# A change to a kernel

A Trainium2 kernel in raw Bass. Each change is traced through the code before it is run; then its result is given, and at the end why.

## The inputs

From the reference program:

~~~python
kernel_name = 'mk_seq_preln_d1_jaxref_r4_292138'
_drawn_inputs = setup_inputs
def setup_inputs(seed: int=0):
    np.random.seed(seed)
    _w = jnp.asarray
    def _L0_attn_setup():
        import jax, jax.numpy as jnp
        import numpy as np
        DIM = 256
        N_HEADS = 16
        HEAD_DIM = DIM // N_HEADS
        D_LATENT = 64
        B, T = (1, 1024)
        key = jax.random.key(seed)
        ks = jax.random.split(key, 6)
        s = 0.02
        return {'x': jax.random.normal(ks[0], (B, T, DIM), dtype=jnp.float32), 'W_DKV': jax.random.normal(ks[1], (DIM, D_LATENT), dtype=jnp.float32) * s, 'W_UK': jax.random.normal(ks[2], (D_LATENT, DIM), dtype=jnp.float32) * s, 'W_UV': jax.random.normal(ks[3], (D_LATENT, DIM), dtype=jnp.float32) * s, 'W_UQ': jax.random.normal(ks[4], (DIM, DIM), dtype=jnp.float32) * s, 'W_O': jax.random.normal(ks[5], (DIM, DIM), dtype=jnp.float32) * s}
    _L0_attn_in = _L0_attn_setup()
    def _L0_ffn_setup():
        import jax, jax.numpy as jnp
        import numpy as np
        D_MODEL = 256
        D_FF = 512
        NUM_EXPERTS = 8
        TOP_K = 2
        BATCH, SEQ = (2, 512)
        key = jax.random.key(seed)
        ks = jax.random.split(key, 5)
        s = 0.02
        x = jax.random.normal(ks[0], (BATCH, SEQ, D_MODEL), jnp.float32)
        Wr = jax.random.normal(ks[1], (D_MODEL, NUM_EXPERTS), jnp.float32) * s
        temp = jnp.ones((1,), jnp.float32)
        W1 = jax.random.normal(ks[2], (NUM_EXPERTS, D_MODEL, 2 * D_FF), jnp.float32) * s
        b1 = jnp.zeros((NUM_EXPERTS, 2 * D_FF), jnp.float32)
        W2 = jax.random.normal(ks[3], (NUM_EXPERTS, D_FF, D_MODEL), jnp.float32) * s
        b2 = jnp.zeros((NUM_EXPERTS, D_MODEL), jnp.float32)
        return {'x': x, 'Wr': Wr, 'temp': temp, 'W1': W1, 'b1': b1, 'W2': W2, 'b2': b2}
    _L0_ffn_in = _L0_ffn_setup()
    _d = {'L0_attn_x': _L0_attn_in['x'], 'L0_attn_W_DKV': _L0_attn_in['W_DKV'], 'L0_attn_W_UK': _L0_attn_in['W_UK'], 'L0_attn_W_UV': _L0_attn_in['W_UV'], 'L0_attn_W_UQ': _L0_attn_in['W_UQ'], 'L0_attn_W_O': _L0_attn_in['W_O'], 'L0_ffn_Wr': _L0_ffn_in['Wr'], 'L0_ffn_temp': _L0_ffn_in['temp'], 'L0_ffn_W1': _L0_ffn_in['W1'], 'L0_ffn_b1': _L0_ffn_in['b1'], 'L0_ffn_W2': _L0_ffn_in['W2'], 'L0_ffn_b2': _L0_ffn_in['b2']}
    _x0 = _d['L0_attn_x']
    _d['L0_attn_x'] = jax.random.normal(jax.random.fold_in(jax.random.key(seed), 1), (4, 1024, 256), dtype=_x0.dtype)
    del _x0
    return _d
def setup_inputs(seed=0):
    import zlib
    import numpy as np
    out = dict(_drawn_inputs(seed))
    spreads = {'L0_ffn_b1': (0.0, 0.8), 'L0_ffn_b2': (0.0, 0.8)}
    factors = {'L0_attn_W_DKV': 8.0,
     'L0_attn_W_UK': 8.0,
     'L0_attn_W_UV': 8.0,
     'L0_attn_W_UQ': 8.0,
     'L0_attn_W_O': 8.0,
     'L0_ffn_W1': 3.029,
     'L0_ffn_W2': 3.007}
    for name, (base, spread) in spreads.items():
        noise = np.random.default_rng([zlib.crc32(name.encode()), seed]).standard_normal(out[name].shape)
        drawn = base * np.exp(spread * noise) if base else spread * noise
        out[name] = jnp.asarray(drawn.astype(out[name].dtype))
    for name, factor in factors.items():
        out[name] = (out[name] * factor).astype(out[name].dtype)
    return out
~~~

## The kernel

This version passes the check below. Parts that the changes do not touch are left out, as marked.

~~~python
from contextlib import ExitStack
import concourse.bass as bass
from concourse import mybir
F32 = mybir.dt.float32
F32R = mybir.dt.float32r
BF16 = mybir.dt.bfloat16
I32 = mybir.dt.int32
ALU = mybir.AluOpType
ACT = mybir.ActivationFunctionType
AX = mybir.AxisListType
P = 128
BATCH, SEQ, D = 4, 1024, 256
NTOK = BATCH * SEQ
DC = D // P
LAT = 64
HEADS, HD = 16, 16
QUAD = 4
NQUAD = BATCH * HEADS // QUAD
CHUNK = 512
NCHUNK = NTOK // CHUNK
TPC = CHUNK // P
QT = SEQ // P
EPS = 1e-5
SCALE = HD ** -0.5
EXPERTS, TOP, FF = 8, 2, 512
FC = FF // P
PARTS = 2
ROW_TILE = 64
STACK = 3 * HD
# ... lines 30 to 33 left out
HALF = 512
PER_HALF = HALF // P
UNITS = QT + PER_HALF
PROB_BLOCKS = [(0, 0), (1, 0), (2, 0), (3, 0), (0, 1), (1, 1), (2, 1), (3, 1), (4, 1), (5, 1), (6, 1), (7, 1)]
MAX_BLOCKS = [(1, 0), (2, 0), (3, 0), (4, 0), (0, 0), (5, 0), (4, 1), (6, 0), (5, 1), (6, 1), (7, 0), (7, 1)]
# ... lines 39 to 41 left out
    j, half = PROB_BLOCKS[u]
    first = max(0, j * P - half * HALF)
    return j, half, first, HALF - first, j >= half * PER_HALF
def max_unit(u):
    i, half = MAX_BLOCKS[u]
# ... lines 47 to 59 left out
RING = 4
NM, NS = 3, 3
NP = 16
LEAD = UNITS + 4
LAG = 2
TURN = 2
TOTAL = NQUAD * UNITS
PER_QUAD = UNITS * QUAD
# ... lines 68 to 74 stand in the diff
GROUP_END = [max(k for k, group in enumerate(GROUP_OF) if group == n) for n in range(9)]
# ... lines 76 to 86 stand in the diff
def at_chunk(step, first, count):
# ... lines 88 to 100 stand in the diff
        if at_chunk(step, 0, CHUNK_STEPS):
# ... lines 102 to 104 left out
        if at_route(step, ADD_AT, 2 * PAIRS) and at_route(step, ADD_AT, 2 * PAIRS)[1] % 2 == 0:
            b, k = at_route(step, ADD_AT, 2 * PAIRS)
            groups.append((step, ("add", b, k // 2)))
        if at_route(step, NORMAL_AT, PAIRS):
# ... lines 109 to 116 stand in the diff
SLOT_TILES = (TOP * NTOK + EXPERTS * (P - 1)) // P
# ... lines 118 to 123 left out
OUT_ROWS = NTOK + P
def fused_phase(nc, dram, x, w_dkv, w_uk, w_uv, w_uq, w_o, w_r, temp, w1, w2, out, arena, tables_of):
    BIG = 3.0e38
# ... lines 127 to 129 left out
    for step in range(TOTAL + TURN + 1):
# ... lines 131 to 135 left out
    aux_at = {group: k for k, (_, group) in enumerate(aux_groups())}
    with ExitStack() as ctx:
        def sb(name, shape, dt=F32):
            return ctx.enter_context(nc.sbuf_tensor(name, shape, dt))
        def ps(name, shape, dt=F32):
            return ctx.enter_context(nc.psum_tensor(name, shape, dt))
        def sem(name):
            return ctx.enter_context(nc.semaphore(name))
        def several(make, n, name, *rest):
            return [make(f"{name}{p}", *rest) for p in range(n)]
        q_st = [stacks[:, w, :, :] for w in range(RING)]
# ... lines 147 to 150 left out
        ident = sb("b_ident", [P, P])
# ... lines 152 to 156 left out
        max_rows = several(sb, 2, "b_max_rows", [PARTS * HT, P])
        ctx_out = several(sb, 2, "b_ctx_out", [P, SEQ])
# ... lines 159 to 173 left out
        part = several(sb, 2, "a_part", [P, PARTS, CHUNK], F32R)
        v_out = several(sb, 2, "a_v", [P, 2, D])
        wo = sb("c_wo", [P, DC, D])
        wr = sb("c_wr", [P, DC, EXPERTS])
        temp_in = sb("c_temp", [P, 1])
        inv_temp = sb("c_inv_temp", [P, 1])
        den_in = sb("c_den_in", [P, P])
        inv_den = sb("c_inv_den", [P, P])
        spread = sb("c_spread", [P, DC, SEQ])
# ... lines 183 to 191 left out
        first_row = sb("c_first_row", [P, BT, ROW])
        second_row = sb("c_second_row", [P, BT, ROW])
# ... lines 194 to 197 left out
        order = sb("r_order", tokens)
        logits = sb("r_logits", tokens)
        rank = sb("r_rank", tokens)
        second = sb("r_second", tokens)
        one_hot = several(sb, 2, "r_one_hot", tokens)
        picked = sb("r_picked", tokens)
        top = several(sb, 2, "r_top", [P, BT])
        key = sb("r_key", [P, BT])
        gap = sb("r_gap", [P, BT])
        power = sb("r_power", [P, BT])
        total = sb("r_total", [P, BT])
        slot_f = sb("r_slot_f", [P, BT])
        slot = several(sb, 2, "r_slot", [P, TOP, BT], I32)
# ... lines 211 to 216 stand in the diff
        scan_ones = sb("r_scan_ones", [P, EXPERTS * BT])
        running = sb("r_running", [P, EXPERTS, BT])
        at_slot = sb("r_at_slot", [P, EXPERTS, BT])
        count = sb("r_count", [P, EXPERTS])
        start = sb("r_start", [P, EXPERTS])
        base = sb("r_base", [P, EXPERTS])
        region = sb("r_region", [P, EXPERTS])
# ... lines 224 to 234 left out
        max_ps = several(ps, NM, "b_max_ps", [P, HALF])
        prob_ps = several(ps, NS, "b_prob_ps", [P, HALF])
# ... lines 237 to 248 stand in the diff
        zeroed = sem("a_zeroed")
# ... lines 250 to 278 left out
        aux_ps_ok = sem("x_aux_ps_ok")
        aux_copied = sem("x_aux_copied")
# ... lines 281 to 291 left out
        rows_ok = sem("b_rows_ok")
        rows_in = several(sem, RING, "b_rows_in")
# ... lines 294 to 298 left out
        ctx_st = several(sem, 2, "b_ctx_st")
        small_in = sem("c_small_in")
# ... lines 301 to 303 left out
        inv_den_ok = sem("c_inv_den_ok")
        inv_st = sem("c_inv_st")
        spread_in = sem("c_spread_in")
# ... lines 307 to 313 left out
        xn2_ok = sem("c_xn2_ok")
        copy_ok = sem("c_copy_ok")
        gap_ok = sem("r_gap_ok")
        power_ok = sem("r_power_ok")
        chosen_ok = sem("r_chosen_ok")
        route_chain = sem("r_route_chain")
        slot_ok = sem("r_slot_ok")
# ... lines 321 to 326 stand in the diff
        late_stats_ok = sem("l_stats_ok")
# ... lines 328 to 339 left out
        def _(sp):
# ... lines 341 to 365 left out
            def load_stack(g):
                b, w = divmod(g, RING)
                if g >= RING:
                    sp.wait_ge(prob_sc_ok, PER_QUAD * (g - RING + 1))
                c, first = divmod(w * QUAD, P // HD)
                if b == 0:
                    sp.wait_ge(start_part_st[c], 16 * 4)
                elif w == 0:
                    for p in range(2):
                        sp.wait_ge(part_st[p], 16 * 2 * DC * b)
                for stack, parts, runs in ((q_st[w], dram["q_parts"], Q_RUNS), (k_st[w], dram["k_parts"], K_RUNS)):
                    rows = parts[c].rearrange("g (r j s) n -> s (g r) j n", r=HD, s=2)
                    for s in range(2):
                        for to, start, n in runs:
                            to += s * ROW_TILE
                            sp.dma_start(stack[to:to + n * HD, :, :].bitcast(F32),
                                         rows[s][start:start + n * HD, first // 2:first // 2 + QUAD // 2,
                                                 b * SEQ:(b + 1) * SEQ]).then_inc(stack_ok[w], 16)
            def load_v(g):
# ... lines 385 to 390 left out
                if g:
# ... lines 392 to 418 stand in the diff
            def spread_den(b):
                sp.wait_ge(inv_den_ok, b + 1)
                if b:
                    sp.wait_ge(heads_ok, 2 * DC * b)
                sp.dma_start(dram["inv"][b * HEADS:(b + 1) * HEADS, :].rearrange("h (t n) -> (h t) n", n=P),
                             inv_den[:]).then_inc(inv_st, 16)
                sp.wait_ge(inv_st, 16 * (b + 1))
                for c in range(DC):
                    first = b * HEADS + c * (P // HD)
                    sp.dma_start(spread[:, c, :], dram["inv"][first:first + P // HD, :].unsqueeze(1).to_broadcast(
                        [P // HD, HD, SEQ])).then_inc(spread_in, 16)
            def load_x2(b):
                if b:
                    sp.wait_ge(xn2_ok, BT * b)
                    sp.wait_ge(x2_st, 16 * b)
                sp.dma_start(x2[:], x[b * SEQ:(b + 1) * SEQ, :].rearrange("(t p) d -> p t d", p=P)).then_inc(
                    x2_in, 16)
# ... lines 436 to 459 left out
            for n in range(4):
# ... lines 461 to 469 stand in the diff
                for j in range(2 * DC):
# ... lines 471 to 474 left out
                if s == UNITS:
                    sp.wait_ge(pad_row_ok, 1)
                    sp.dma_start(out[NTOK:OUT_ROWS, :], pad_row[:, 0:D]).then_inc(spare_st, 16)
# ... lines 478 to 488 stand in the diff
                g, u = divmod(s - LEAD - LAG - UNITS - 1, UNITS)
                if u == 0 and 0 <= g < NQUAD:
                    store_ctx(g)
# ... lines 492 to 507 stand in the diff
                sp.dma_start(w2_sb[:, e, :, :], w2[e].rearrange("(f p) n -> p f n", p=P)).then_inc(w_in[e], 16)
            sp.wait_ge(late_x2_ok, PAIRS)
            sp.dma_start(out[LATE * SEQ:BATCH * SEQ, :].rearrange("(t p) d -> p t d", p=P), x2[:]).then_inc(x2_st, 16)
# ... lines 511 to 517 left out
        def _(pool):
# ... lines 519 to 589 left out
            def second_weights(b):
                pool.wait_ge(slot_ok, TOP * b + 1)
                if b:
                    pool.wait_ge(second_in_slot, 16 * BT * b)
                nc.gpsimd.tensor_copy(second_row[:, :, ROW_W], second_weight[b % 2][:]).then_inc(second_ok, 1)
                nc.gpsimd.tensor_copy(second_row[:, :, ROW_ID].bitcast(I32), token_id[b % 2][:]).then_inc(second_ok, 1)
            def scatter(b, n):
                k, t = divmod(n, BT)
                row, done = (first_row, first_in_slot) if k == 0 else (second_row, second_in_slot)
                if n == 0:
                    pool.wait_ge(xn2_ok, BT * (b + 1))
# ... lines 601 to 615 stand in the diff
                    nc.gpsimd.tensor_copy(
                        wuq_rh[:, d, m * P:(m + 1) * P].rearrange("p (r h) -> p r h", r=HD),
                        wuq[:, d, m * P:(m + 1) * P].rearrange("p (h r) -> p r h", r=HD)).then_inc(w_order_ok, 1)
# ... lines 619 to 622 left out
            for c in range(2):
                tiles_of = slice(c * TPC, (c + 1) * TPC)
# ... lines 625 to 631 stand in the diff
                    pool.wait_ge(var_ok, chunk - 1)
# ... lines 633 to 638 left out
                for t in range(PAIRS):
                    if at_route(s, ADD_AT + 2 * t + 2):
                        residual(at_route(s, ADD_AT + 2 * t + 2)[0], t)
                if at_route(s, NORMAL_AT - 2):
# ... lines 643 to 652 stand in the diff
                unit = s - LEAD
# ... lines 654 to 663 left out
        def _(dve):
            done = {norm_chain: 0, norm2_chain: 0, route_chain: 0}
            def then(ins, on):
                done[on] += 1
                ins.then_inc(on, 1)
                dve.wait_ge(on, done[on])
            def wide(ap, n=EXPERTS):
                return ap.unsqueeze(2).to_broadcast([P, ap.shape[1], n])
# ... lines 672 to 712 left out
            def invert(b):
                dve.wait_ge(den_in_ok, 16 * (b + 1))
                if b:
                    dve.wait_ge(inv_st, 16 * b)
                nc.vector.reciprocal(inv_den[:], den_in[:]).then_inc(inv_den_ok, 1)
# ... lines 718 to 749 left out
            def start_rest(n):
                dve.wait_ge(start_hi_ok, n + 1)
                nc.vector.tensor_tensor(start_part[n][:, 1, :].bitcast(F32R), start_ps[(6 + n) % 8][:],
                                        start_part[n][:, 0, :], ALU.subtract).then_inc(start_lo_ok, 1)
            def late_heads(k):
# ... lines 755 to 764 stand in the diff
                dve.wait_ge(late_proj_ok, t + 1)
# ... lines 766 to 783 left out
            def batch_norm(b):
# ... lines 785 to 832 stand in the diff
                    nc.vector.tensor_copy(slot[b % 2][:, k, :], slot_f[:]).then_inc(slot_ok, 1)
# ... lines 834 to 868 left out
            nc.vector.tensor_copy(start_ckvT[:, CHUNK:2 * CHUNK], start_ps[5][0:LAT, :]).then_inc(start_ckvT_ok[1], 1)
# ... lines 870 to 878 stand in the diff
                    combine(NQUAD - 1, s - TOTAL)
                if at_chunk(s, -7, 1):
                    chunk_norm(at_chunk(s, -7, 1)[0])
                if at_chunk(s, -3, 2):
# ... lines 883 to 890 stand in the diff
                if at_route(s, NORMAL_AT - 3):
                    batch_norm(at_route(s, NORMAL_AT - 3)[0])
                if at_route(s, NORMAL_AT - 1, 2):
# ... lines 894 to 906 stand in the diff
            for t in range(PAIRS):
# ... lines 908 to 910 left out
            for t in range(BT):
# ... lines 912 to 921 stand in the diff
# ... lines 922 to 945 left out
            def normal_copied(b, t):
                act.wait_ge(aux_ps_ok, aux_at["normal", b, t] + 1)
# ... lines 948 to 962 stand in the diff
                act.wait_ge(rows_ps_ok, g + 1)
# ... lines 964 to 969 stand in the diff
# ... lines 970 to 973 left out
            def aux_copies(s):
                if at_chunk(s, 0, CHUNK_STEPS) and at_chunk(s, 0, CHUNK_STEPS)[1] in GROUP_END:
                    project_copied(*at_chunk(s, 0, CHUNK_STEPS))
                if at_route(s, ADD_AT, 2 * PAIRS) and at_route(s, ADD_AT, 2 * PAIRS)[1] % 2:
                    b, k = at_route(s, ADD_AT, 2 * PAIRS)
# ... lines 979 to 984 stand in the diff
# ... lines 985 to 996 left out
            def late_turned(t):
                act.wait_ge(late_xT_ps_ok, t + 1)
                nc.scalar.activation(normalT[:, 2 * t:2 * t + 2, :, :].rearrange("p t c n -> p (t c n)"),
                                     late_ps[t][:], ACT.Copy).then_inc(late_xnT_ok[0], 1)
            act.dma_start(wuq, w_uq.rearrange("(c p) n -> p c n", p=P)).then_inc(w_order_in, 16)
# ... lines 1002 to 1007 stand in the diff
            nc.scalar.activation(start_ckvT[:, 0:CHUNK], start_ps[4][0:LAT, :], ACT.Copy).then_inc(start_ckvT_ok[0], 1)
# ... lines 1009 to 1012 left out
# ... lines 1013 to 1027 stand in the diff
                    if q == 2:
# ... lines 1029 to 1037 stand in the diff
                if place[item] < NM:
# ... lines 1039 to 1152 left out
            def counts(b):
                pe.wait_ge(aux_copied, aux_at["count", b])
                pe.wait_ge(chosen_ok, b + 1)
# ... lines 1156 to 1161 stand in the diff
                if at_route(s, ADD_AT, 2 * PAIRS):
                    heads_added(*at_route(s, ADD_AT, 2 * PAIRS))
                if at_route(s, NORMAL_AT, PAIRS):
# ... lines 1165 to 1172 stand in the diff
                    for t in range(TPC):
# ... lines 1174 to 1197 left out
            def start_values(n):
                pe.wait_ge(start_lo_ok, n + 1)
                for i in range(2):
                    t = 2 * n + i
# ... lines 1202 to 1207 stand in the diff
                    for c in range(DC):
# ... lines 1209 to 1231 left out
            for n in range(4):
# ... lines 1233 to 1240 stand in the diff
                for q in range(QUAD):
                    n = s * QUAD + q
                    if s < TOTAL:
# ... lines 1244 to 1253 stand in the diff
                late_normal(t)
# ... lines 1255 to 1259 left out
def expert_phase(nc, dram, arena, b_dram, tables_of, out):
    with ExitStack() as ctx:
        def sb(name, shape, dt=F32):
            return ctx.enter_context(nc.sbuf_tensor(name, shape, dt))
        def ps(name, shape, dt=F32):
            return ctx.enter_context(nc.psum_tensor(name, shape, dt))
        def sem(name):
            return ctx.enter_context(nc.semaphore(name))
        U, B = SLOT_UNROLL, ROW_BUFS
# ... lines 1269 to 1272 left out
        ident = sb("e_ident", [P, P])
# ... lines 1274 to 1286 left out
        rows_ok = [sem(f"e_rows_ok{n}") for n in range(B)]
# ... lines 1288 to 1322 left out
        def _(sp):
            for e in range(EXPERTS):
# ... lines 1325 to 1330 stand in the diff
                sp.sem_inc(w_ready, 1)
# ... lines 1332 to 1466 left out
def build(nc, x, w_dkv, w_uk, w_uv, w_uq, w_o, w_r, temp, w1, b1, w2, b2, out):
    dram = {
        "q_parts": nc.dram_tensor("q_parts", [DC, PARTS, P, NTOK], F32).ap(),
# ... lines 1470 to 1506 left out
~~~

## The check

Each version is built for the chip and then run in the instruction-level simulator with its race detector on. The run must end, and the outputs must be finite and agree with the reference within bounds. A version can fail by a data race, a semaphore race, a deadlock, NaN or inf, wrong values, a read of memory that it has not written, or a refusal by the build. The simulator fills memory that was never written with NaN and refuses most reads of bytes that still belong to an earlier tile.

## Change 1, to the kernel above

~~~diff
--- before.py
+++ after.py
@@ -68,7 +68,8 @@
 PERIOD = PER_QUAD
 COMBINE_STEPS = 3
 HT = QUAD * QT
-CHUNK_AT = [7, 19]
+CHUNK_AT = [7, 20]
+FIRST_CHUNK_AT = [17, 29]
 CHUNK_STEPS = 12
 GROUP_OF = [0, 1, 2, 2, 3, 3, 4, 4, 5, 6, 7, 8]
 TURN_GROUPS, LATENT_GROUP, QK_GROUP, V_GROUP = DC, 2, 3, 7
@@ -76,11 +77,13 @@
 SPLIT_AT = [6, 8, 9, 10]
 BT = SEQ // P
 PAIRS = BT // 2
-HEADS_AT, ADD_AT, NORMAL_AT = 27, 32, 44
-ROUTER_AT, COUNT_AT, SCATTER_AT = 48, 52, 55
+LOAD_AT, INVERT_AT, SPREAD_AT, HEADS_AT, ADD_AT, NORMAL_AT = 20, 23, 24, 28, 32, 44
+ROUTER_AT, CHOOSE_AT, COUNT_AT, SCATTER_AT = 48, 50, 67, 75
+CHOOSE_STEPS, FIND_STEPS = 9, 6
 LATE = BATCH - 1
-LAST = BATCH * PERIOD + 24
+LAST = BATCH * PERIOD + 36
 START_PARTS = 3
+START_BUSY = 4
 def turned_at(step):
     g, u = divmod(step - TURN, UNITS)
     return g - 1 if u == 0 and 1 <= g <= NQUAD else None
@@ -88,13 +91,19 @@
     period, slot = divmod(step - first, PERIOD)
     if 0 <= period and period + 1 < BATCH:
         for i in range(2):
-            k = slot - CHUNK_AT[i]
+            k = slot - (CHUNK_AT if period else FIRST_CHUNK_AT)[i]
             if 0 <= k < count:
                 return 2 * (period + 1) + i, k
     return None
 def at_route(step, first, count=1):
     batch, k = divmod(step - first - PERIOD, PERIOD)
     return (batch, k) if 0 <= batch < LATE and k < count else None
+def at_count(step, first, count=1):
+    batch, k = divmod(step - first - PERIOD, PERIOD)
+    if 0 <= batch < LATE - 1 and k < count:
+        return batch, k
+    k = step - first + COUNT_AT - CHOOSE_AT - CHOOSE_STEPS - PERIOD * LATE
+    return (LATE - 1, k) if 0 <= k < count else None
 def aux_groups():
     groups = []
     for step in range(LAST):
@@ -109,8 +118,8 @@
             groups.append((step, ("normal", *at_route(step, NORMAL_AT, PAIRS))))
         if at_route(step, ROUTER_AT):
             groups.append((step, ("router", at_route(step, ROUTER_AT)[0])))
-        if at_route(step, COUNT_AT):
-            groups.append((step, ("count", at_route(step, COUNT_AT)[0])))
+        if at_count(step, COUNT_AT):
+            groups.append((step, ("count", at_count(step, COUNT_AT)[0])))
     return groups + [(LAST, ("router", LATE)), (LAST, ("count", LATE))]
 REGION = NTOK + P
 ROW_W, ROW_ID, ROW = D, D + 1, D + 2
@@ -211,6 +220,7 @@
         token_f = sb("r_token_f", [P, BT])
         token_id = several(sb, 2, "r_token_id", [P, BT], I32)
         second_weight = several(sb, 2, "r_second_weight", [P, BT])
+        counted = sb("r_counted", [P, 2 * EXPERTS * BT])
         chosen = sb("r_chosen", [P, EXPERTS, BT], BF16)
         before = sb("r_before", [P, P], BF16)
         ones = sb("r_ones", [P, P], BF16)
@@ -237,12 +247,14 @@
         acc_ps = ps("b_acc_ps", [P, HALF])
         aux_ps = ps("x_aux_ps", [P, HALF])
         start_ps = max_ps + prob_ps + [acc_ps, aux_ps]
-        late_ps = max_ps + prob_ps[0:1]
+        late_spread_ps = max_ps + prob_ps[0:1]
+        late_ps = prob_ps[1:3] + max_ps[0:2]
+        spread_to = spread[:].rearrange("p c (t n) -> p c t n", n=P)
         logit_ps = aux_ps[:, 0:EXPERTS * BT].rearrange("p (t e) -> p t e", t=BT)
         prefix_flat = aux_ps[:, 0:EXPERTS * BT]
         total_flat = aux_ps[:, EXPERTS * BT:2 * EXPERTS * BT]
-        prefix_ps = prefix_flat.rearrange("p (e t) -> p e t", t=BT)
-        total_ps = total_flat.rearrange("p (e t) -> p e t", t=BT)
+        prefix = counted[:, 0:EXPERTS * BT].rearrange("p (e t) -> p e t", t=BT)
+        per_tile = counted[:, EXPERTS * BT:2 * EXPERTS * BT]
         w_order_in = sem("a_w_order_in")
         w_project_in = sem("a_w_project_in")
         w_order_ok = sem("a_w_order_ok")
@@ -321,6 +333,10 @@
         first_in_slot = sem("r_first_in_slot")
         second_in_slot = sem("r_second_in_slot")
         second_ok = sem("r_second_ok")
+        den_st = several(sem, 2, "c_den_st")
+        late_zero_ok = sem("l_zero_ok")
+        late_const_ok = sem("l_const_ok")
+        late_spread_ok = sem("l_spread_ok")
         late_heads_ok = sem("l_heads_ok")
         late_proj_ok = sem("l_proj_ok")
         late_x2_ok = sem("l_x2_ok")
@@ -392,27 +408,20 @@
                     sp.wait_ge(v_aug_ok, g)
                 sp.dma_start(v_in[:], dram["v"].rearrange("(b t p) d -> b p t d", b=BATCH, p=P)[
                     b, :, :, w * QUAD * HD:(w + 1) * QUAD * HD]).then_inc(v_in_ok, 16)
-            def load_max_rows(g):
-                w = g % RING
-                sp.wait_ge(rows_ok, g + 1)
-                for n in range(PARTS):
-                    for s in range(2):
-                        to = s * ROW_TILE + STACK + n
-                        of = n * HT + s * HT // 2
-                        sp.dma_start(q_st[w][to:to + 1, :, :].bitcast(F32).rearrange("o j (t n) -> o (j t) n", n=P),
-                                     max_rows[g % 2][of:of + HT // 2, :]).then_inc(rows_in[w], 16)
             def store_ctx(g):
                 sp.wait_ge(acc_out[1], g + 1)
                 sp.dma_start(dram["den"][g * QUAD:(g + 1) * QUAD, :],
-                             ctx_out[g % 2][1:P:2 * HD, :]).then_inc(ctx_st[g % 2], 16)
+                             ctx_out[g % 2][1:P:2 * HD, :]).then_inc(den_st[g % 2], 16)
                 sp.dma_start(dram["ctx"][g], ctx_out[g % 2][:]).then_inc(ctx_st[g % 2], 16)
             def load_heads(b):
                 for p in range(2):
-                    sp.wait_ge(ctx_st[p], 32 * RING // 2 * (b + 1))
+                    sp.wait_ge(den_st[p], 16 * RING // 2 * (b + 1))
                 sp.dma_start(den_in[:], dram["den"][b * HEADS:(b + 1) * HEADS, :].rearrange(
                     "h (t n) -> (h t) n", n=P)).then_inc(den_in_ok, 16)
                 if b:
                     sp.wait_ge(aux_ps_ok, aux_at["router", b - 1] + 1)
+                for p in range(2):
+                    sp.wait_ge(ctx_st[p], 16 * RING // 2 * (b + 1))
                 context = dram["ctx"].rearrange("g (q s) n -> s (g q) n", s=2)[0]
                 sp.dma_start(heads[:], context[b * D:(b + 1) * D, :].rearrange("(c p) n -> p c n", p=P)).then_inc(
                     heads_in, 16)
@@ -461,9 +470,6 @@
                 store_start_v(n)
             load_x(2)
             load_v(0)
-            sp.dma_start(wo[:], w_o.rearrange("(c p) n -> p c n", p=P)).then_inc(small_in, 16)
-            sp.dma_start(wr[:], w_r.rearrange("(c p) n -> p c n", p=P)).then_inc(small_in, 16)
-            sp.dma_start(temp_in[:], temp.rearrange("(o n) -> o n", o=1).to_broadcast([P, 1])).then_inc(small_in, 16)
             for s in range(LAST):
                 if at_chunk(s, -12, 1) and at_chunk(s, -12, 1)[0] > 2:
                     load_x(at_chunk(s, -12, 1)[0])
@@ -478,11 +484,9 @@
                     for n in range(SPARE):
                         first = EXPERTS * REGION + n * P
                         sp.dma_start(dram["rows"][first:first + P, :], pad_row[:]).then_inc(spare_st, 16)
-                if turned_at(s - 1) is not None:
-                    load_max_rows(turned_at(s - 1))
-                g, u = divmod(s + UNITS, UNITS)
-                if u == 0 and 0 < g < NQUAD:
-                    load_stack(g)
+                for g in range(1, NQUAD):
+                    if s == g * UNITS - (5 if g == RING else UNITS):
+                        load_stack(g)
                 g, u = divmod(s + 3, UNITS)
                 if u == 0 and 0 < g < NQUAD:
                     load_v(g)
@@ -492,16 +496,17 @@
                 g, u = divmod(s - LEAD - LAG - UNITS - 1, UNITS)
                 if u == 0 and NQUAD - RING <= g < NQUAD - 1:
                     free_stack(g)
-                if at_route(s, HEADS_AT - 6):
-                    load_heads(at_route(s, HEADS_AT - 6)[0])
-                if at_route(s, HEADS_AT - 2):
-                    spread_den(at_route(s, HEADS_AT - 2)[0])
-                    load_x2(at_route(s, HEADS_AT - 2)[0])
+                if at_route(s, LOAD_AT):
+                    load_heads(at_route(s, LOAD_AT)[0])
+                if at_route(s, SPREAD_AT):
+                    spread_den(at_route(s, SPREAD_AT)[0])
+                if at_route(s, LOAD_AT + 2):
+                    load_x2(at_route(s, LOAD_AT + 2)[0])
                 if at_route(s, ADD_AT + 12):
                     store_x2(at_route(s, ADD_AT + 12)[0])
-            load_x2(LATE)
+                if s == LATE * PERIOD + PERIOD + 2:
+                    load_x2(LATE)
             load_heads(LATE)
-            spread_den(LATE)
             free_stack(NQUAD - 1)
             sp.wait_ge(pv_ok, TOTAL)
             for e in range(EXPERTS):
@@ -601,15 +606,25 @@
                 elif t == 0:
                     pool.wait_ge(slot_ok, TOP * (b + 1))
                     pool.wait_ge(second_ok, 2 * (b + 1))
-                    pool.wait_ge(copy_ok, 2 * (b + 1))
+                    pool.wait_ge(copy_ok, PAIRS * (b + 1))
                 to = bass.IndirectOffsetOnAxis(ap=slot[b % 2][:, k, t:t + 1], axis=0)
                 nc.gpsimd.indirect_dma_start(out=dram["rows"], out_offset=to, in_=row[:, t, :],
                                              in_offset=None).then_inc(done, 16)
+            def late_constant():
+                per_chunk = P // HD
+                nc.gpsimd.memset(spread[:], 0.0).then_inc(late_zero_ok, 1)
+                pool.wait_ge(late_zero_ok, 1)
+                nc.gpsimd.affine_select(out=spread_to.rearrange("p c t (h r) -> p c t h r", r=HD),
+                                        in_=spread_to.rearrange("p c t (h r) -> p c t h r", r=HD),
+                                        compare_op=ALU.not_equal, fill=1.0, base=0,
+                                        pattern=[[-BT * per_chunk, DC], [-1, BT], [-BT, per_chunk], [0, HD]],
+                                        channel_multiplier=1).then_inc(late_const_ok, 1)
             nc.gpsimd.memset(ident[:], 0.0).then_inc(zeroed, 1)
             nc.gpsimd.memset(minus_half[:], -0.5).then_inc(zeroed, 1)
             pool.wait_ge(zeroed, 2)
             nc.gpsimd.affine_select(out=ident[:], in_=ident[:], compare_op=ALU.not_equal, fill=1.0, base=0,
                                     pattern=[[-1, P]], channel_multiplier=1).then_inc(ident_ok, 1)
+            constants()
             pool.wait_ge(w_order_in, 32)
             for d in range(DC):
                 for m in range(DC):
@@ -625,7 +640,6 @@
                 pool.wait_ge(start_var_ok, c + 1)
                 inverse_root(c, mean_var2[:, tiles_of, 1], var_eps2[:, tiles_of], rstd2[:, tiles_of],
                              newton2[:, tiles_of], start_chain, start_rstd_ok)
-            constants()
             for s in range(LAST):
                 if at_chunk(s, -6, 1):
                     chunk = at_chunk(s, -6, 1)[0]
@@ -643,10 +657,12 @@
                     b = at_route(s, NORMAL_AT - 2)[0]
                     pool.wait_ge(var2_ok, b + 1)
                     inverse_root(b, mean_var2[:, :, 1], var_eps2[:], rstd2[:], newton2[:], rstd2_chain, rstd2_ok)
-                if at_route(s, SCATTER_AT - 1):
-                    second_weights(at_route(s, SCATTER_AT - 1)[0])
-                if at_route(s, SCATTER_AT, TOP * BT):
-                    scatter(*at_route(s, SCATTER_AT, TOP * BT))
+                if at_count(s, SCATTER_AT - 1):
+                    second_weights(at_count(s, SCATTER_AT - 1)[0])
+                if at_count(s, SCATTER_AT, TOP * BT):
+                    scatter(*at_count(s, SCATTER_AT, TOP * BT))
+                if s == LATE * PERIOD + HEADS_AT + 2 * DC + 4:
+                    late_constant()
                 g, u = divmod(s - PER_HALF * 2, UNITS)
                 if u == 0 and 0 <= g < NQUAD:
                     v_copy(g)
@@ -755,10 +771,9 @@
                 half, c = divmod(k, DC)
                 if k == 0:
                     dve.wait_ge(heads_in, 16 * BATCH)
-                    dve.wait_ge(spread_in, 16 * DC * BATCH)
+                dve.wait_ge(late_spread_ok, k + 1)
                 tile = heads[:, c, half * CHUNK:(half + 1) * CHUNK]
-                nc.vector.tensor_tensor(tile, tile, spread[:, c, half * CHUNK:(half + 1) * CHUNK],
-                                        ALU.mult).then_inc(late_heads_ok, 1)
+                nc.vector.tensor_tensor(tile, tile, late_spread_ps[k][:], ALU.mult).then_inc(late_heads_ok, 1)
             def late_residual(t):
                 if t == 0:
                     dve.wait_ge(x2_in, 16 * BATCH)
@@ -785,48 +800,66 @@
                 for t in range(BT):
                     last = nc.vector.bn_aggr(mean_var2[:, t, :], stats2[:, t, :])
                 last.then_inc(var2_ok, 1)
-            def best(k, values):
-                then(nc.vector.tensor_reduce(top[k][:], values[:], AX.X, ALU.max), route_chain)
-                then(nc.vector.tensor_tensor(rank[:], values[:], wide(top[k][:]), ALU.is_equal), route_chain)
-                then(nc.vector.tensor_tensor(rank[:], rank[:], order[:], ALU.mult), route_chain)
-                then(nc.vector.tensor_reduce(key[:], rank[:], AX.X, ALU.max), route_chain)
-                then(nc.vector.tensor_tensor(one_hot[k][:], order[:], wide(key[:]), ALU.is_equal), route_chain)
-            def choose_first(b):
-                dve.wait_ge(aux_ps_ok, aux_at["router", b] + 1)
-                nc.vector.tensor_scalar(logits[:], logit_ps, inv_temp[:, 0:1], None, ALU.mult).then_inc(aux_copied, 1)
-                dve.wait_ge(aux_copied, aux_at["router", b] + 1)
-                best(0, logits)
-            def choose_second(b):
-                then(nc.vector.tensor_scalar(second[:], one_hot[0][:], -BIG, BIG / 2, ALU.mult, ALU.add), route_chain)
-                then(nc.vector.tensor_tensor(second[:], second[:], logits[:], ALU.min), route_chain)
-                best(1, second)
-                nc.vector.tensor_tensor(chosen[:].rearrange("p e t -> p t e"), one_hot[0][:], one_hot[1][:],
-                                        ALU.add).then_inc(chosen_ok, 1)
-                nc.vector.tensor_tensor(gap[:], top[1][:], top[0][:], ALU.subtract).then_inc(gap_ok, 1)
-                then(nc.vector.tensor_tensor(base[:], region[:], start[:], ALU.add), route_chain)
-            def weigh(b):
-                dve.wait_ge(power_ok, b + 1)
-                then(nc.vector.tensor_scalar(total[:], power[:], 1.0, None, ALU.add), route_chain)
-                then(nc.vector.reciprocal(total[:], total[:]), route_chain)
-                nc.vector.tensor_copy(first_row[:, :, ROW_W], total[:])
-                nc.vector.tensor_copy(first_row[:, :, ROW_ID].bitcast(I32), token_f[:])
-                nc.vector.tensor_tensor(second_weight[b % 2][:], power[:], total[:], ALU.mult)
-                nc.vector.tensor_copy(token_id[b % 2][:], token_f[:])
-                then(nc.vector.tensor_scalar(token_f[:], token_f[:], float(SEQ), None, ALU.add), route_chain)
-            def find_slots(b):
-                index = aux_at["count", b]
-                dve.wait_ge(aux_ps_ok, index + 1)
-                then(nc.vector.tensor_tensor_scan(running[:].rearrange("p e t -> p (e t)"), scan_ones[:],
-                                                  total_flat, 0.0, ALU.mult, ALU.add), route_chain)
-                then(nc.vector.tensor_tensor(at_slot[:], running[:], total_ps, ALU.subtract), route_chain)
-                then(nc.vector.tensor_tensor(count[:], running[:, :, BT - 1], at_slot[:, :, 0], ALU.subtract),
-                     route_chain)
-                then(nc.vector.tensor_tensor(base[:], base[:], at_slot[:, :, 0], ALU.subtract), route_chain)
-                then(nc.vector.tensor_tensor(at_slot[:], at_slot[:], wide(base[:], BT), ALU.add), route_chain)
-                nc.vector.tensor_tensor(at_slot[:], at_slot[:], prefix_ps, ALU.add).then_inc(aux_copied, 1)
-                dve.wait_ge(aux_copied, index + 1)
-                then(nc.vector.tensor_tensor(start[:], start[:], count[:], ALU.add), route_chain)
-                for k in range(TOP):
+            def best(k, values, part):
+                if part == 0:
+                    then(nc.vector.tensor_reduce(top[k][:], values[:], AX.X, ALU.max), route_chain)
+                    then(nc.vector.tensor_tensor(rank[:], values[:], wide(top[k][:]), ALU.is_equal), route_chain)
+                else:
+                    then(nc.vector.tensor_tensor(rank[:], rank[:], order[:], ALU.mult), route_chain)
+                    then(nc.vector.tensor_reduce(key[:], rank[:], AX.X, ALU.max), route_chain)
+                    then(nc.vector.tensor_tensor(one_hot[k][:], order[:], wide(key[:]), ALU.is_equal), route_chain)
+            def choose(b, part):
+                if part == 0:
+                    dve.wait_ge(aux_ps_ok, aux_at["router", b] + 1)
+                    nc.vector.tensor_scalar(logits[:], logit_ps, inv_temp[:, 0:1], None, ALU.mult).then_inc(
+                        aux_copied, 1)
+                    dve.wait_ge(aux_copied, aux_at["router", b] + 1)
+                elif part == 1:
+                    best(0, logits, 0)
+                elif part == 2:
+                    best(0, logits, 1)
+                elif part == 3:
+                    then(nc.vector.tensor_scalar(second[:], one_hot[0][:], -BIG, BIG / 2, ALU.mult, ALU.add),
+                         route_chain)
+                    then(nc.vector.tensor_tensor(second[:], second[:], logits[:], ALU.min), route_chain)
+                elif part == 4:
+                    best(1, second, 0)
+                elif part == 5:
+                    best(1, second, 1)
+                elif part == 6:
+                    nc.vector.tensor_tensor(chosen[:].rearrange("p e t -> p t e"), one_hot[0][:], one_hot[1][:],
+                                            ALU.add).then_inc(chosen_ok, 1)
+                    nc.vector.tensor_tensor(gap[:], top[1][:], top[0][:], ALU.subtract).then_inc(gap_ok, 1)
+                    then(nc.vector.tensor_tensor(base[:], region[:], start[:], ALU.add), route_chain)
+                elif part == 7:
+                    dve.wait_ge(power_ok, b + 1)
+                    then(nc.vector.tensor_scalar(total[:], power[:], 1.0, None, ALU.add), route_chain)
+                    then(nc.vector.reciprocal(total[:], total[:]), route_chain)
+                else:
+                    nc.vector.tensor_copy(first_row[:, :, ROW_W], total[:])
+                    nc.vector.tensor_copy(first_row[:, :, ROW_ID].bitcast(I32), token_f[:])
+                    nc.vector.tensor_tensor(second_weight[b % 2][:], power[:], total[:], ALU.mult)
+                    nc.vector.tensor_copy(token_id[b % 2][:], token_f[:])
+                    then(nc.vector.tensor_scalar(token_f[:], token_f[:], float(SEQ), None, ALU.add), route_chain)
+            def find_slots(b, part):
+                if part == 0:
+                    dve.wait_ge(aux_copied, aux_at["count", b] + 1)
+                    then(nc.vector.tensor_tensor_scan(running[:].rearrange("p e t -> p (e t)"), scan_ones[:],
+                                                      per_tile, 0.0, ALU.mult, ALU.add), route_chain)
+                    then(nc.vector.tensor_tensor(at_slot[:].rearrange("p e t -> p (e t)"),
+                                                 running[:].rearrange("p e t -> p (e t)"), per_tile,
+                                                 ALU.subtract), route_chain)
+                elif part == 1:
+                    then(nc.vector.tensor_tensor(count[:], running[:, :, BT - 1], at_slot[:, :, 0], ALU.subtract),
+                         route_chain)
+                    then(nc.vector.tensor_tensor(base[:], base[:], at_slot[:, :, 0], ALU.subtract), route_chain)
+                elif part == 2:
+                    then(nc.vector.tensor_tensor(at_slot[:], at_slot[:], wide(base[:], BT), ALU.add), route_chain)
+                    then(nc.vector.tensor_tensor(at_slot[:], at_slot[:], prefix, ALU.add), route_chain)
+                elif part == 3:
+                    then(nc.vector.tensor_tensor(start[:], start[:], count[:], ALU.add), route_chain)
+                else:
+                    k = part - 4
                     then(nc.vector.tensor_tensor(picked[:], one_hot[k][:], at_slot[:].rearrange("p e t -> p t e"),
                                                  ALU.mult), route_chain)
                     then(nc.vector.tensor_reduce(slot_f[:], picked[:], AX.X, ALU.add), route_chain)
@@ -870,9 +903,10 @@
             for n in range(8):
                 start_rest(n)
             dve.wait_ge(const_ok, ROUTE_CONSTS)
-            dve.wait_ge(small_in, 48)
-            then(nc.vector.reciprocal(inv_temp[:], temp_in[:]), route_chain)
             for s in range(LAST):
+                if s == PERIOD:
+                    dve.wait_ge(small_in, 48)
+                    then(nc.vector.reciprocal(inv_temp[:], temp_in[:]), route_chain)
                 if s < TOTAL:
                     maxima(s)
                 elif s < TOTAL + COMBINE_STEPS:
@@ -883,8 +917,8 @@
                     chunk, k = at_chunk(s, -3, 2)
                     normalise(chunk, 2 * k)
                     normalise(chunk, 2 * k + 1)
-                if at_route(s, HEADS_AT - 3):
-                    invert(at_route(s, HEADS_AT - 3)[0])
+                if at_route(s, INVERT_AT):
+                    invert(at_route(s, INVERT_AT)[0])
                 for t in range(PAIRS):
                     if at_route(s, ADD_AT + 2 * t + 3):
                         statistics(at_route(s, ADD_AT + 2 * t + 3)[0], t)
@@ -894,13 +928,10 @@
                     b, k = at_route(s, NORMAL_AT - 1, 2)
                     for t in range(k * PAIRS, (k + 1) * PAIRS):
                         normalise2(b, t)
-                if at_route(s, ROUTER_AT + 2):
-                    choose_first(at_route(s, ROUTER_AT + 2)[0])
-                if at_route(s, ROUTER_AT + 3):
-                    choose_second(at_route(s, ROUTER_AT + 3)[0])
-                if at_route(s, COUNT_AT + 1):
-                    weigh(at_route(s, COUNT_AT + 1)[0])
-                    find_slots(at_route(s, COUNT_AT + 1)[0])
+                if at_route(s, CHOOSE_AT, CHOOSE_STEPS):
+                    choose(*at_route(s, CHOOSE_AT, CHOOSE_STEPS))
+                if at_count(s, COUNT_AT + 1, FIND_STEPS):
+                    find_slots(*at_count(s, COUNT_AT + 1, FIND_STEPS))
             invert(LATE)
             for k in range(2 * DC):
                 late_heads(k)
@@ -912,10 +943,10 @@
                 normalise2(LATE, t)
             late_turned(1)
             late_turned(3)
-            choose_first(LATE)
-            choose_second(LATE)
-            weigh(LATE)
-            find_slots(LATE)
+            for part in range(CHOOSE_STEPS):
+                choose(LATE, part)
+            for part in range(FIND_STEPS):
+                find_slots(LATE, part)
             tables()
         @block.scalar
         def _(act):
@@ -948,15 +979,17 @@
                 nc.scalar.activation(normalT[:, 2 * t:2 * t + 2, :, :].rearrange("p t c n -> p (t c n)"), aux_ps[:],
                                      ACT.Copy).then_inc(aux_copied, 1)
             def second_copy(b, k):
-                act.wait_ge(xn2_ok, BT * (b + 1))
-                if b:
-                    act.wait_ge(second_in_slot, 16 * BT * b)
-                half = slice(k * PAIRS, (k + 1) * PAIRS)
-                nc.scalar.activation(second_row[:, half, 0:D], first_row[:, half, 0:D], ACT.Copy).then_inc(copy_ok, 1)
+                if k == 0:
+                    act.wait_ge(xn2_ok, BT * (b + 1))
+                    if b:
+                        act.wait_ge(second_in_slot, 16 * BT * b)
+                pair = slice(2 * k, 2 * k + 2)
+                nc.scalar.activation(second_row[:, pair, 0:D], first_row[:, pair, 0:D], ACT.Copy).then_inc(copy_ok, 1)
             def acc_copy(g, half):
                 act.wait_ge(pv_ok, g * UNITS + HALF_DONE[half])
                 if g >= 2 and half == 0:
-                    act.wait_ge(ctx_st[g % 2], 32 * (g // 2))
+                    act.wait_ge(ctx_st[g % 2], 16 * (g // 2))
+                    act.wait_ge(den_st[g % 2], 16 * (g // 2))
                 nc.scalar.activation(ctx_out[g % 2][:, half * HALF:(half + 1) * HALF], acc_ps[:],
                                      ACT.Copy).then_inc(acc_out[half], 1)
             def rows_copy(g):
@@ -964,6 +997,18 @@
                 if g >= 2:
                     act.wait_ge(rows_in[(g - 2) % RING], 32 * PARTS * ((g - 2) // RING + 1))
                 nc.scalar.activation(max_rows[g % 2][:], turned_ps(g)[0:PARTS * HT, :], ACT.Copy).then_inc(rows_ok, 1)
+            def load_max_rows(g):
+                w = g % RING
+                act.wait_ge(rows_ok, g + 1)
+                for n in range(PARTS):
+                    for s in range(2):
+                        to = s * ROW_TILE + STACK + n
+                        of = n * HT + s * HT // 2
+                        act.dma_start(q_st[w][to:to + 1, :, :].bitcast(F32).rearrange("o j (t n) -> o (j t) n", n=P),
+                                      max_rows[g % 2][of:of + HT // 2, :]).then_inc(rows_in[w], 16)
+            def count_copied(b):
+                act.wait_ge(aux_ps_ok, aux_at["count", b] + 1)
+                nc.scalar.activation(counted[:], aux_ps[:, 0:2 * EXPERTS * BT], ACT.Copy).then_inc(aux_copied, 1)
             def exponential(n):
                 width = prob_unit(prob_at(n)[0] % UNITS)[3]
                 act.wait_ge(prob_sc_ok, n + 1)
@@ -979,6 +1024,8 @@
                     proj_copied(b, k // 2)
                 if at_route(s, NORMAL_AT, PAIRS):
                     normal_copied(*at_route(s, NORMAL_AT, PAIRS))
+                if at_count(s, COUNT_AT):
+                    count_copied(at_count(s, COUNT_AT)[0])
             def power_of(b):
                 act.wait_ge(gap_ok, b + 1)
                 nc.scalar.activation(power[:], gap[:], ACT.Exp).then_inc(power_ok, 1)
@@ -1002,6 +1049,9 @@
             act.dma_start(wuk, w_uk).then_inc(w_order_in, 16)
             act.dma_start(wdkv[:], w_dkv.rearrange("(c p) n -> p c n", p=P)).then_inc(w_project_in, 16)
             act.dma_start(wuv[:], w_uv).then_inc(w_project_in, 16)
+            act.dma_start(wo[:], w_o.rearrange("(c p) n -> p c n", p=P)).then_inc(small_in, 16)
+            act.dma_start(wr[:], w_r.rearrange("(c p) n -> p c n", p=P)).then_inc(small_in, 16)
+            act.dma_start(temp_in[:], temp.rearrange("(o n) -> o n", o=1).to_broadcast([P, 1])).then_inc(small_in, 16)
             for c in range(2):
                 start_turned(c)
             act.wait_ge(start_ckv_ps_ok, 1)
@@ -1013,15 +1063,16 @@
             for s in range(LAST):
                 if turned_at(s) is not None:
                     rows_copy(turned_at(s))
+                    load_max_rows(turned_at(s))
                 g, u = divmod(s - LEAD, UNITS)
                 if u == LAG and 0 < g <= NQUAD:
                     acc_copy(g - 1, 1)
                 if u == HALF_DONE[0] + LAG and 0 <= g < NQUAD:
                     acc_copy(g, 0)
-                if at_route(s, COUNT_AT):
-                    power_of(at_route(s, COUNT_AT)[0])
-                if at_route(s, NORMAL_AT + 5, 2):
-                    second_copy(*at_route(s, NORMAL_AT + 5, 2))
+                if at_route(s, CHOOSE_AT + 6):
+                    power_of(at_route(s, CHOOSE_AT + 6)[0])
+                if at_route(s, NORMAL_AT + 5, PAIRS):
+                    second_copy(*at_route(s, NORMAL_AT + 5, PAIRS))
                 for q in range(QUAD):
                     if 0 <= s - LEAD < TOTAL:
                         exponential((s - LEAD) * QUAD + q)
@@ -1029,9 +1080,10 @@
                         aux_copies(s)
             late_turned(0)
             late_turned(2)
-            for k in range(2):
+            for k in range(PAIRS):
                 second_copy(LATE, k)
             power_of(LATE)
+            count_copied(LATE)
         @block.tensor
         def _(pe):
             def bank_free(item):
@@ -1156,6 +1208,8 @@
                 flat = chosen[:].rearrange("p e t -> p (e t)")
                 nc.tensor.matmul(prefix_flat, before[:], flat, start=True, stop=True)
                 nc.tensor.matmul(total_flat, ones[:], flat, start=True, stop=True).then_inc(aux_ps_ok, 1)
+            def keep_busy():
+                nc.tensor.matmul(aux_ps[:], ident[:], wo[:].rearrange("p c n -> p (c n)"), start=True, stop=True)
             def aux(s):
                 if at_chunk(s, 0, CHUNK_STEPS):
                     project(*at_chunk(s, 0, CHUNK_STEPS))
@@ -1165,8 +1219,10 @@
                     normal_turned(*at_route(s, NORMAL_AT, PAIRS))
                 if at_route(s, ROUTER_AT, 2):
                     router(*at_route(s, ROUTER_AT, 2))
-                if at_route(s, COUNT_AT):
-                    counts(at_route(s, COUNT_AT)[0])
+                if at_count(s, COUNT_AT):
+                    counts(at_count(s, COUNT_AT)[0])
+                if s < LEAD:
+                    keep_busy()
             def start_turn(c):
                 pe.wait_ge(start_xn_ok, c + 1)
                 for d in range(DC):
@@ -1202,6 +1258,15 @@
                     last = nc.tensor.matmul(start_ps[(6 + n) % 8][:, i * D:(i + 1) * D],
                                             start_ckvT[:, t * P:(t + 1) * P], wuv[:], start=True, stop=True)
                 last.then_inc(start_v_ps_ok, 1)
+            def late_spread(k):
+                half, c = divmod(k, DC)
+                if k == 0:
+                    pe.wait_ge(inv_den_ok, BATCH)
+                    pe.wait_ge(late_const_ok, 1)
+                for t in range(TPC):
+                    last = nc.tensor.matmul(late_spread_ps[k][:, t * P:(t + 1) * P],
+                                            spread_to[:, c, half * TPC + t, :], inv_den[:], start=True, stop=True)
+                last.then_inc(late_spread_ok, 1)
             def late_add(t):
                 pe.wait_ge(late_heads_ok, (2 * t * P // CHUNK + 1) * DC)
                 for i in range(2):
@@ -1233,8 +1298,10 @@
                 start_values(n)
             pe.wait_ge(start_lo_ok, 8)
             pe.wait_ge(start_v_ok, 4)
+            pe.wait_ge(small_in, 48)
+            for n in range(START_BUSY):
+                keep_busy()
             pe.wait_ge(const_ok, ROUTE_CONSTS)
-            pe.wait_ge(small_in, 48)
             for s in range(LAST):
                 if turned_at(s) is not None:
                     max_rows_transposed(turned_at(s))
@@ -1244,10 +1311,11 @@
                         max_scores(n)
                     if 0 <= s - LEAD < TOTAL:
                         prob_scores(n - LEAD * QUAD)
-                    if q == 1:
-                        aux(s)
+                aux(s)
                 if 0 <= s - LEAD - LAG < TOTAL:
                     products(s - LEAD - LAG)
+            for k in range(2 * DC):
+                late_spread(k)
             for t in range(PAIRS):
                 late_add(t)
             for t in range(PAIRS):
@@ -1325,6 +1393,8 @@
                 for n in range(2):
                     sp.dma_start(bias[n][:, e, :], b_dram[n][e:e + 1, :].to_broadcast(
                         [P, b_dram[n].shape[1]])).then_inc(bias_in[e], 16)
+                if e == 0:
+                    sp.wait_ge(rows_ok[0], 16)
             for e in range(EXPERTS):
                 sp.wait_ge(w_in[e], 32)
                 sp.wait_ge(bias_in[e], 32)
~~~

### Trace

1. Hunks in order.
- Constants: `CHUNK_AT` [7, 20], `FIRST_CHUNK_AT` [17, 29], new route times, `LAST` +36; `at_count` added.
- Allocation: `counted` added; `late_ps` becomes prob 1, prob 2, max 0, max 1; `late_spread_ps` is max 0-2 and prob 0; `spread_to` is a view of `spread`. New semaphores `den_st`, `late_zero_ok`, `late_const_ok`, `late_spread_ok`.
- SP: `load_max_rows` and the three `small_in` loads leave; `load_heads` waits split; `load_stack(4)` moves to step 43; `spread_den(LATE)` dropped; `load_x2(LATE)` at 194.
- Pool: `constants()` earlier, `late_constant`, scatter by `at_count`, `copy_ok` counts PAIRS.
- DVE: choosing and slot finding cut into parts; `late_heads` reads PSUM; `inv_temp` at step 48.
- ACT: `load_max_rows`, `count_copied`, `second_copy` by pairs, weight loads.
- PE: `keep_busy`, `late_spread`, `aux(s)` after the q loop.
- Expert phase: a wait on `rows_ok[0]`.

2. Step arithmetic. UNITS = 8 + 4 = 12, LEAD = 16, PERIOD = 48, TOTAL = 192, LAST = 228. Chunk 2 runs at 17..28 and chunk 3 at 29..40. Chunk 4 runs at 55..66, chunk 5 at 68..79. Router of batch 0 is at 96, its second step at 97, choose at 98..106, count at 115. Slot 115 - 96 = 19 lies between 7..18 and 20..31, so no two groups share a step. Batch 1 counts at 163. For batch 2, k = step - 50 - 9 - 144, so count is at 203, find at 204..209, scatter at 211..226. All end before 228, and `aux_at` stays ordered by step on PE.

3. Does `keep_busy` overwrite unread data in `aux_ps`? That bank is `start_ps[7]`. Its start readers are the high and low splits and the V copy; `pe.wait_ge(start_lo_ok, 8)` and `pe.wait_ge(start_v_ok, 4)` precede it. Operands: `wo` is covered by `pe.wait_ge(small_in, 48)`, now above it; 2*256 = 512 fp32 columns fill one bank. In the loop it runs for steps 0..15, and the first real group is at 17. No reader touches the bank in between, and PE writes in order. `turned_ps` at step 14 is in an unseen line; the `place` ring points to the max banks.

4. Can `aux(s)` after q = 3 deadlock with ACT's `aux_copies(s)` at q == 2? ACT has then issued exponentials q = 0, 1, 2 of step s. PE's q = 3 probability score needs one of three prob banks, so the exponential of q = 0. That is already done. PE reaches `aux(s)`, and ACT goes on.

5. `power_of` at step 56 + 48 + 48b stands before ACT's exponentials and needs `gap_ok` from part 6 of the same step on DVE. DVE first runs `maxima(s)`, which needs PE's four max scores. PE interleaves max then prob; only prob q = 3 needs an exponential of step s, and max q = 3 is issued before it. DVE can finish part 6, and no cycle forms.

6. `load_max_rows` on ACT: SP had waited on `prob_sc_ok` before the reuse of `q_st[w]`. Does ACT know that quad g-4 is finished? It issues at step 12(g+1)+2, after exponentials through 4(12g - 2) = 48g - 8 units, each with `act.wait_ge(prob_sc_ok, n + 1)`. Quad g-4 needs 48(g-3). The order holds. The rows go to 48 and 49 of each half, beside the 48 stacked rows that `load_stack` fills. `act.wait_ge(rows_ok, g + 1)` orders the source, and four DMAs give 64 = 32 * PARTS.

7. `load_stack(4)` at 43 waits on `part_st` 64. Chunk 3 ends at 40 and its last QK split is k = 10, step 39. The exact store lines are left out; the start at 43 leaves room for them. Max scores of quad 4 start at 48 and wait on the stack. `load_v(4)` comes at 45.

8. Split context counts: each parity has two groups per batch, so `16 * RING // 2 * (b + 1)` is 32 for b = 0 on both semaphores. `acc_copy(g, 0)` waits 16 * (g // 2) on each, exactly the earlier stores. `store_ctx(3)` is at 67, `load_heads(0)` at 68, invert 71, spread 72, heads 76. `store_ctx(15)` at 211 precedes `load_heads(LATE)`.

9. `late_constant` at 180: heads of batch 2 run at 172..175. Neither DVE's nor ACT's printed loop scales heads in the periods, so Pool reads `spread` in an unseen line. `late_zero_ok` orders the select. The pattern selects p = 64c + t + 8h, matching `"h (t n) -> (h t) n"` with 8 heads per c. The matmul gives row (h, r) the inverse of head 8c + h, block t. `late_heads` multiplies columns half*512, c. Values agree, with one PSUM operand.

10. Banks at the tail. `late_spread(0)` writes max 0 after `inv_den_ok` BATCH, which DVE raises after all maxima. Prob 0 was last read by exponentials that the products had to await. `late_add(2)` rewrites max 0; it waits (4*128//512 + 1)*2 = 4 `late_heads_ok`, so all four reads are over. `late_add(0)` writes prob 1, unused by the spread.

11. Count path. `count_copied` moves 128 columns into `counted`, [P, 128], before DVE's `aux_copied` wait. `aux_copied` index + 1 cannot be met early, since each later group awaits the earlier copy. Is `counted` overwritten while read? Find of batch 0 ends at 121; the next copy needs `chosen_ok` from DVE at 152. Batch 2 finds at 204..209 and LATE follows on DVE. `start` is updated in part 3 before the next part 6 reads it. `first_row` weights are written in part 8 before `slot_ok`, which scatter awaits. Late ACT order is copies, power, count; DVE asks in that order.

12. `inv_temp` is formed at 48, before the first router at 96. The moved `small_in` loads still give 48. `load_x2(LATE)` at 194 follows `store_x2(2)` at 188 and normalisation at 187 and 188. `constants()` bodies are left out; an aliasing of arena bytes there cannot be judged.

13. Expert phase: `sp.wait_ge(rows_ok[0], 16)` stands before SP raises `w_ready`. If the row loads came after `w_ready`, or from SP itself later, this would hang; if the row semaphore is cleared in a loop, it could race. The issuing lines are left out, so this stays open.

14. Weighing: every printed path closes. The riskiest new access is the ACT row load into `q_st`, closed by `act.wait_ge(prob_sc_ok, n + 1)`. The residual risk lies in the expert wait and the moved constants. The forecast is a pass.

Verdict before the run: it passes the check (chance of passing: 73 in 100).

### Result

The version passed the check. It also gave the right result on a Trainium2 chip.

## Why change 1 passed

A near version failed with a semaphore race:

~~~text
SemaphoreRace: Activation (I-4178) waits for semaphore $200 c_den_st >= 16, which can be met by SP (I-156) (incremented it to 16) and also by SP (I-186) (incremented it to 32): on hardware the wait may pass after either.
~~~

From that version to this one:

~~~diff
--- before.py
+++ after.py
@@ -82,5 +82,5 @@
 CHOOSE_STEPS, FIND_STEPS = 9, 6
 LATE = BATCH - 1
-LAST = BATCH * PERIOD + 24
+LAST = BATCH * PERIOD + 36
 START_PARTS = 3
 START_BUSY = 4
@@ -334,5 +334,5 @@
         second_in_slot = sem("r_second_in_slot")
         second_ok = sem("r_second_ok")
-        den_st = sem("c_den_st")
+        den_st = several(sem, 2, "c_den_st")
         late_zero_ok = sem("l_zero_ok")
         late_const_ok = sem("l_const_ok")
@@ -412,8 +412,9 @@
                 sp.wait_ge(acc_out[1], g + 1)
                 sp.dma_start(dram["den"][g * QUAD:(g + 1) * QUAD, :],
-                             ctx_out[g % 2][1:P:2 * HD, :]).then_inc(den_st, 16)
+                             ctx_out[g % 2][1:P:2 * HD, :]).then_inc(den_st[g % 2], 16)
                 sp.dma_start(dram["ctx"][g], ctx_out[g % 2][:]).then_inc(ctx_st[g % 2], 16)
             def load_heads(b):
-                sp.wait_ge(den_st, 16 * RING * (b + 1))
+                for p in range(2):
+                    sp.wait_ge(den_st[p], 16 * RING // 2 * (b + 1))
                 sp.dma_start(den_in[:], dram["den"][b * HEADS:(b + 1) * HEADS, :].rearrange(
                     "h (t n) -> (h t) n", n=P)).then_inc(den_in_ok, 16)
@@ -989,5 +990,5 @@
                 if g >= 2 and half == 0:
                     act.wait_ge(ctx_st[g % 2], 16 * (g // 2))
-                    act.wait_ge(den_st, 16 * (g - 1))
+                    act.wait_ge(den_st[g % 2], 16 * (g // 2))
                 nc.scalar.activation(ctx_out[g % 2][:, half * HALF:(half + 1) * HALF], acc_ps[:],
                                      ACT.Copy).then_inc(acc_out[half], 1)
~~~

The likeliest break is the wait before the reuse of `ctx_out`. `store_ctx` sends two DMAs from each buffer, and `den_st` now counts the denominator store separately. The passing version keeps one counter per buffer: `.then_inc(den_st[g % 2], 16)` and `act.wait_ge(den_st[g % 2], 16 * (g // 2))`.

For g = 2 the wait is 16 on `den_st[0]`, and only the store of g = 0 can have raised it. The store of g = 2 waits on `acc_out[1]`, which ACT raises only after that wait. For g = 4 the value 32 needs both g = 0 and g = 2. So each counter has at most one store in flight. `load_heads` asks 32(b + 1) of each: two stores per batch.

The near version had one `den_st` and waited `16 * (g - 1)`, so 16 at g = 2. `acc_copy` waits for no store when g < 2, so the stores of g = 0 and g = 1 can both be in flight. The message says 16 can be met by I-156 and also by I-186, likely those two stores. ACT's wait may then pass after either.

The diff also raises `LAST` from 216 to 228. The message does not concern that line: it is a separate repair, since Pool's loop over `range(LAST)` would end at step 215, inside the scatter of batch 2 at steps 211..226.

The rule comes from the message. The Trainium skill's DMA page agrees: completion is not FIFO per issuing engine, and it advises one semaphore per in-flight slot.

The trace in hindsight. The forecast was right. Step 8 came nearest: its values (16 * (g // 2) on each counter, 32 per batch) hold on recount. It showed that the totals match, but did not ask whether another store could supply the same 16, which is what the near version got wrong.

Steps 7, 12 and 13 named left-out lines: the part stores, the `constants()` bodies and the row loads of the expert phase. Step 9 inferred that Pool reads `spread`, and step 4 took the bank assignment from an unseen ring. The pass leaves no fault reported there for this input in the simulator. The chip's right result is separate evidence from its own run.

To carry over. When a change gives one of two DMA stores from a double buffer its own semaphore, check that each store on a counter which a wait does not count is ordered after that wait or after the stores that it counts. A matching total does not show which store met the wait.
